# A change to a kernel

A Trainium2 kernel in raw Bass. Each change is traced through the code before it is run; then its result is given, and at the end why.

## The inputs

The reference program's inputs, by name, type and shape:

~~~text
x: float32 [50000, 64]
src: int32 [50000]
dst: int32 [50000]
edge_attr_64: float32 [50000, 64]
edge_type_64: int32 [50000]
L0_gnn_W: float32 [128, 256]
L0_gnn_att: float32 [1, 4, 128]
L0_gnn_bias: float32 [64]
L0_gnn_bn_gamma: float32 [4]
L0_gnn_bn_beta: float32 [4]
L2_gnn_rel_embed: float32 [64, 64]
L2_gnn_W: float32 [64, 64]
L3_gnn_W: float32 [64, 64]
L3_gnn_b: float32 [64]
L3_gnn_Wr: float32 [64, 64]
L3_gnn_br: float32 [64]
~~~

## The kernel

This version passes the check below. Parts that the changes do not touch are left out, as marked.

~~~python
import concourse.bass as bass
from concourse import mybir
from contextlib import ExitStack
P = 128
D = 64
N = 50000
TILES = 392
NPAD = TILES * P
K = 4
CHUNK = K * P
CHUNKS = TILES // K
LAST_REAL = N - (CHUNKS - 1) * CHUNK
# ... lines 13 to 19 left out
SORT_F = SORT_N // P
# ... lines 21 to 26 left out
LOG_TOP = 40.0
LN_EPS = 1e-5
SEGS = 32
SEG_LEN = NPAD // SEGS
STEPS = 2 * TILES
# ... lines 32 to 37 stand in the diff
fp32 = mybir.dt.float32
bf16 = mybir.dt.bfloat16
i32 = mybir.dt.int32
u32 = mybir.dt.uint32
ALU = mybir.AluOpType
ACT = mybir.ActivationFunctionType
AX = mybir.AxisListType.X
def gnn_kernel(nc, x, rec, src, dst, ident, w0, att, bias0, gamma, beta, samehead,
# ... lines 46 to 56 left out
    rec2 = dram("rec2", (NPAD, 2 * D + 2), i32)
    y2 = dram("y2", (NPAD, D))
    hop0 = dram("hop0", (NPAD, D))
    same_src = dram("same_src", (SORT_N,))
    sp_j = dram("sp_j", (CHUNKS, P, K * HEADS * D))
# ... lines 62 to 64 left out
    with ctx:
        def sb_in(c, name, shape, dt=fp32):
            return c.enter_context(nc.sbuf_tensor("sb_" + name, shape, dt))
        def ps_in(c, name, shape):
            return c.enter_context(nc.psum_tensor("ps_" + name, shape, fp32))
        def sem_in(c, name):
            return nc.alloc_semaphore(name=name)
        def sb(name, shape, dt=fp32):
            return sb_in(ctx, name, shape, dt)
        def sem(name):
            return ctx.enter_context(nc.semaphore(name))
        by_src = sb("by_src", [P, SORT_F, 3], i32)
        by_dst = sb("by_dst", [P, SORT_F], i32)
        type_of = sb("type_of", [P, TILES])
        inv_cnt = sb("inv_cnt", [P, TILES])
        inv_root = sb("inv_root", [P, TILES])
# ... lines 81 to 86 stand in the diff
        minus_half = sb("minus_half", [P, ROWS])
        ready = sem("ready")
        node_stack = ExitStack()
        node = [sb_in(node_stack, f"node{a}", [P, SORT_F + 2]) for a in range(2)]
        def await_in_loop(eng, semaphore, value):
            eng.wait_ge(semaphore, value)
            eng.sem_inc(ready, 1)
        def fresh(m, slots):
            return isinstance(m, int) and m < slots
        def pipeline(eng, count, parts, slots=2, peel_last=False):
            most = max(lag for _, lag in parts)
            low = (most + 2 * slots - 1) // slots * slots
            high = (count - 1 if peel_last else count) // slots * slots
            def straight(n):
                for f, lag in parts:
                    m = n - lag
                    if 0 <= m < count:
                        f(m, m % slots, m // slots, m < slots)
            for n in range(low):
                straight(n)
            with eng.Fori(low // slots, high // slots) as i:
                for r in range(slots):
                    for f, lag in parts:
                        s = (r - lag) % slots
                        f(i * slots + (r - lag), s, i + (r - lag - s) // slots, False)
            for n in range(high, count + most):
                straight(n)
        def times(s, slots):
            return (CHUNKS - s + slots - 1) // slots
        def rows_of(table, m, width=None):
            return table.rearrange("(c p k) f -> p c (k f)", p=P, k=ROWS)[:, bass.ds(m, 1), :]
# ... lines 118 to 135 left out
        def node_pass(kind, x_in, x_new, h_new):
# ... lines 137 to 139 left out
            with ExitStack() as c:
# ... lines 141 to 178 left out
                def _(sp):
# ... lines 180 to 205 left out
                    pipeline(sp, NCHUNKS, {"first": [(load, 0), (store_h, 6)],
# ... lines 207 to 215 left out
                def _(pool):
# ... lines 217 to 230 left out
                    def bias(m, s, h, first):
# ... lines 232 to 236 left out
                    if kind == "l2":
# ... lines 238 to 240 left out
                        pipeline(pool, NCHUNKS, [(norm_part, 3), (bias, 1)], ns)
                    else:
                        pipeline(pool, NCHUNKS, [(norm_part, 2)], ns)
                @block.vector
                def _(dve):
# ... lines 246 to 275 left out
                    def outputs(m, s, h, first):
# ... lines 277 to 280 left out
                        v.tensor_tensor(gn[s][:, :, :].rearrange("p (j b) f -> p j b f", b=2),
                                        o_now[:, :, 0, :].rearrange("p j (b f) -> p j b f", b=2),
                                        inv_root[:, bass.ds(m * ROWS, ROWS)].rearrange("p (j b o) -> p j b o", b=2, o=1).to_broadcast([P, ROWS // 2, 2, D]),
# ... lines 284 to 289 left out
                    if kind == "l2":
                        pipeline(dve, NCHUNKS, [(spread, 3), (finish_x, 1), (center, 1), (outputs, 6)], ns)
                    else:
                        pipeline(dve, NCHUNKS, [(spread, 2), (front, 0), (center, 0)], ns)
                @block.scalar
                def _(act):
                    def turn_y(m, s, h, first):
                        act.wait_ge(fs["yt"], m + 1)
                        if not fresh(m, 2):
                            act.wait_ge(fs["z"], m - 1)
                        nc.scalar.copy(yt[s % 2][:, :], ps_yt[:, 0:ROWS * D]).then_inc(fs["ytc"], 1)
                    def slope(m, s, h, first):
                        act.wait_ge(fs["z"], m + 1)
                        if not fresh(m, 2):
                            act.wait_ge(fs["lrelu"], m - 1)
                        nc.scalar.activation(tmp[s % 2][:, :, :].rearrange("p k f -> p (k f)"), ps_z[s % 2][:, 0:ROWS * D], ACT.Copy,
                                             scale=0.2).then_inc(fs["zs"], 1)
                    def square(m, s, h, first):
                        act.wait_ge(node_cent, base + m + 1)
                        if not fresh(m, len(sq)):
                            act.wait_ge(node_var, base + m + 1 - len(sq))
                        nc.scalar.activation(sq[s % len(sq)][:, :, :], cent[s][:, :, :], ACT.Square).then_inc(node_sq, 1)
                    def relu(m, s, h, first):
# ... lines 313 to 318 left out
                        nc.scalar.activation(hn[s][:, :, :], norm[s][:, :, :], ACT.Relu).then_inc(node_h, 1)
# ... lines 320 to 328 left out
                if kind == "l2":
                    @block.tensor
                    def _(pe):
# ... lines 332 to 356 left out
                        def last(m, s, h, first):
# ... lines 358 to 386 left out
        def hold(sp, lo, hi):
            for n in range(lo, hi):
                if n < CHUNKS:
                    if n >= FS:
                        sp.wait_ge(held_out[n % FS], 16 * (n // FS))
                    sp.dma_start(held[n % FS].bitcast(i32)[:, :, :], edges_of(rec, n)).then_inc(held_in[n % FS], 16)
                m = n - 3
                if 0 <= m < CHUNKS:
                    sp.wait_ge(held_got[m % FS], 16 * K * (m // FS + 1))
                    sp.dma_start(edges_of(rec2, m), held[m % FS].bitcast(i32)[:, :, :]).then_inc(held_out[m % FS], 16)
        def fetch(pool, lo, hi):
            for m in range(lo, hi):
                pool.wait_ge(held_in[m % FS], 16 * (m // FS + 1))
                for k in range(K):
                    pool.indirect_dma_start(held[m % FS][:, k, D:2 * D], None, h0,
                                            bass.IndirectOffsetOnAxis(far[:, m * K + k:m * K + k + 1], 0)).then_inc(held_got[m % FS], 16)
        with ExitStack() as c:
# ... lines 404 to 411 left out
            below = [sb_in(c, f"below{a}", [P, SORT_F]) for a in range(2)]
# ... lines 413 to 439 left out
            def _(sp):
                sp.dma_start(raw[0][:, :], src.rearrange("(p f) -> p f", p=P)).then_inc(loaded, 16)
                sp.dma_start(raw[1][:, :], dst.rearrange("(p f) -> p f", p=P)).then_inc(loaded, 16)
                sp.dma_start(eye[:, :], ident).then_inc(loaded, 16)
# ... lines 444 to 452 left out
            def _(dve):
                v = nc.vector
                done = [0, 0]
                def link(a, ins):
                    done[a] += 1
                    ins.then_inc(chain[a], 1)
                def after(a):
                    if done[a]:
                        dve.wait_ge(chain[a], done[a])
                dve.wait_ge(far_in, 16)
                v.tensor_scalar(far_parts[0][:, :], far[:, :], 7, 7, ALU.logical_shift_right, ALU.bitwise_and).then_inc(far_made, 1)
# ... lines 464 to 471 left out
                v.tensor_scalar(signs_t[:, 0:1], pidi[:, :], 1, None, ALU.logical_shift_right).then_inc(signed, 1)
# ... lines 473 to 476 left out
                for m in range(1, 8):
                    v.tensor_scalar(signs_i[:, m:m + 1], signs_t[:, 1:2], m - 1, 1, ALU.logical_shift_right,
# ... lines 479 to 484 left out
                for a in range(2):
                    link(a, v.tensor_scalar(below[a][:, :], raw[a][:, :], float(SPLIT), None, ALU.is_lt))
                    link(a, v.tensor_scalar(work[a][:, :], raw[a][:, :], -2.0, float(NEG_TOP + POS_OFF), ALU.mult, ALU.add))
                for a in range(2):
                    after(a)
                    link(a, v.tensor_tensor(work[a][:, :], work[a][:, :], below[a][:, :], ALU.mult))
                for a in range(2):
                    after(a)
                    link(a, v.scalar_tensor_tensor(high[a][:, :], raw[a][:, :], float(-POS_OFF), work[a][:, :],
# ... lines 494 to 497 left out
                for a in range(2):
                    after(a)
                    link(a, v.tensor_tensor(key[a][0].bitcast(i32)[:, :], high[a][:, :], payload[a][:, :], ALU.bitwise_or))
# ... lines 501 to 509 left out
                def stage(a, bit, last):
# ... lines 511 to 513 left out
                    for side, op in ((0, ALU.min), (1, ALU.max)):
                        ins = v.tensor_tensor(tv[:, :, side, :], sv[:, :, 0, :], sv[:, :, 1, :], op)
                        if last:
# ... lines 517 to 560 left out
                for a in range(2):
                    after(a)
                    bits = key[a][at[a]].bitcast(i32)
                    link(a, v.tensor_scalar(high[a][:, :], bits[:, :], 16, None, ALU.logical_shift_right))
                    link(a, v.tensor_scalar(raw[a][:, :], bits[:, :], 0xFFFF, None, ALU.bitwise_and))
                    link(a, v.memset(node[a][:, :], -1.0))
                for a in range(2):
                    after(a)
                    link(a, v.tensor_scalar(below[a][:, :], high[a][:, :], 32768.0, None, ALU.is_ge))
                    link(a, v.tensor_scalar(work[a][:, :], high[a][:, :], -2.0, float(NEG_TOP - POS_OFF), ALU.mult, ALU.add))
                for a in range(2):
                    after(a)
                    link(a, v.tensor_tensor(work[a][:, :], work[a][:, :], below[a][:, :], ALU.mult))
                for a in range(2):
                    after(a)
                    v.scalar_tensor_tensor(node[a][:, 1:SORT_F + 1], high[a][:, :], float(POS_OFF), work[a][:, :],
                                           ALU.add, ALU.add).then_inc(decoded[a], 1)
                def rows(a, to, of):
                    link(a, v.tensor_scalar(high_part[a][:, :], of, 7, 7, ALU.logical_shift_right, ALU.bitwise_and))
                    link(a, v.tensor_scalar(low_part[a][:, :], of, 127, 3, ALU.bitwise_and, ALU.logical_shift_left))
                    after(a)
                    link(a, v.tensor_tensor(high_part[a][:, :], high_part[a][:, :], low_part[a][:, :], ALU.bitwise_or))
                    link(a, v.tensor_scalar(top_part[a][:, :], of, 0x1FC00, None, ALU.bitwise_and))
# ... lines 584 to 600 left out
            def _(pe):
# ... lines 602 to 607 left out
                for k in range(FIRST_CROSS, 17):
                    for half in range(2):
                        n = 2 * (k - FIRST_CROSS) + half
                        for a in range(2):
# ... lines 612 to 615 left out
                            for j in range(4):
                                piece = s[:, j * P:(j + 1) * P] if half == 0 else \
                                    s.rearrange("p (q j) -> p j q", j=4)[:, j, :]
                                ins = nc.tensor.transpose(turned[a][:, j, :], piece, eye[:, :])
# ... lines 620 to 622 left out
                for n, (a, source, _, made) in enumerate(FINALS):
                    pe.wait_ge(decoded[a], made)
                    for j in range(4):
                        ins = nc.tensor.transpose(final[n][:, j, :], source[:, j * P:(j + 1) * P], eye[:, :])
# ... lines 627 to 652 left out
        with ExitStack() as c:
            c.enter_context(nc.cleanup_on_exit())
            HALF = STEPS // 2
            step_i = sb_in(c, "step_i", [P, STEPS], i32)
            step_no = sb_in(c, "step_no", [P, STEPS])
            lane_i = sb_in(c, "lane_i", [P, P], i32)
            tile_i = sb_in(c, "tile_i", [P, 4], i32)
            tile_no = sb_in(c, "tile_no", [P, 4])
# ... lines 661 to 666 stand in the diff
            picked = [[sb_in(c, f"picked{a}{j}", [P, STEPS]) for j in range(4)] for a in range(2)]
            below_end = [sb_in(c, f"below_end{a}", [P, STEPS]) for a in range(2)]
            ends = [sb_in(c, f"ends{a}", [P, 1]) for a in range(2)]
            all_ones = sb_in(c, "all_ones", [P, P])
            ei = [sb_in(c, f"ei{a}", [1, STEPS], i32) for a in range(2)]
            ni = [sb_in(c, f"ni{a}", [1, STEPS], i32) for a in range(2)]
            slot_i = [sb_in(c, f"slot_i{a}", [1, STEPS], i32) for a in range(2)]
            part_i = [sb_in(c, f"part_i{a}", [1, GROUPS // 2], i32) for a in range(2)]
            full_i = [sb_in(c, f"full_i{a}", [1, GROUPS // 2], i32) for a in range(2)]
            ps_tile = [ps_in(c, f"p_tile{a}", [P, 2, 512]) for a in range(2)]
# ... lines 677 to 689 left out
            def _(pool):
# ... lines 691 to 693 left out
                pool.iota(step_i[:, :], pattern=[[1, STEPS]], base=0, channel_multiplier=0).then_inc(p_made, 1)
                pool.iota(lane_i[:, :], pattern=[[1, P]], base=0, channel_multiplier=0).then_inc(p_made, 1)
                pool.memset(all_ones[:, :], 1.0).then_inc(p_made, 1)
                fetch(pool, FRONT, CHUNKS)
            @block.sync
            def _(sp):
                hold(sp, FRONT, CHUNKS + 3)
# ... lines 701 to 703 left out
            def _(dve):
                done = [0, 0]
                def link(a, ins):
                    done[a] += 1
                    ins.then_inc(p_dve[a], 1)
                def after(a):
                    dve.wait_ge(p_dve[a], done[a])
# ... lines 711 to 714 left out
                for a in sides:
                    after(a)
                    link(a, v.tensor_scalar(last_i[a][:, :], last_i[a][:, :], 7, None, ALU.logical_shift_right))
# ... lines 718 to 720 left out
                link(0, v.tensor_scalar(bound[:, :], pid[:, :], float(ROWS), None, ALU.mult))
                v.tensor_copy(lane[:, :], lane_i[:, :])
                for a in sides:
                    after(a)
                    link(a, v.tensor_copy(last[a][:, :], last_i[a][:, :]))
                for a in sides:
                    after(0)
                    after(a)
                    link(a, v.tensor_tensor(last[a][:, :], last[a][:, :], tile_no[:, :], ALU.add))
                for a in sides:
                    after(a)
                    link(a, v.tensor_scalar(past[a][:, :], step_no[:, :], last[a][:, 0:1], None, ALU.is_gt))
                for j in range(1, 4):
                    for a in sides:
                        after(a)
                        ins = v.scalar_tensor_tensor(past[a][:, :], step_no[:, :], last[a][:, j:j + 1], past[a][:, :], ALU.is_gt, ALU.add)
# ... lines 737 to 740 left out
                for a in sides:
                    dve.wait_ge(p_tile[a], 1)
                    tiles_now = ps_tile[a][:, :, 0:HALF]
# ... lines 744 to 748 left out
                    dve.sem_inc(p_taken[a], 1)
                for a in sides:
                    link(a, v.tensor_tensor(node_tile[a][:, :], step_no[:, :], edge_tile[a][:, :], ALU.subtract))
                for a in sides:
                    after(a)
                    link(a, v.tensor_scalar(below_end[a][:, :], node_tile[a][:, :], bound[:, 0:1], None, ALU.is_lt))
                    link(a, v.tensor_scalar(ei[a][:, :], edge_tile[a][0:1, :], float(TILES - 1), None, ALU.min))
# ... lines 756 to 762 left out
                for a in sides:
                    link(a, v.tensor_scalar(tables[a][:, :, 0:8], of_group(ei[a]), float(WIDE), None, ALU.mult))
                    link(a, v.tensor_scalar(slot_i[a][:, :], ni[a][:, :], RING - 1, None, ALU.bitwise_and))
                    link(a, v.tensor_copy(part_i[a][:, :], of_group(ei[a])[:, :, 7]))
                    link(a, v.tensor_scalar(full_i[a][:, :], of_group(ni[a])[:, :, 7], 3, None, ALU.logical_shift_right))
                for a in sides:
                    after(a)
                    link(a, v.tensor_scalar(tables[a][:, :, 12:20], of_group(slot_i[a]), float(P), None, ALU.mult))
                    link(a, v.tensor_scalar(tables[a][:, :, 8], part_i[a][:, :], -1.0, float(TILES), ALU.mult, ALU.add))
                    link(a, v.tensor_scalar(tables[a][:, :, 9], full_i[a][:, :], -1.0, float(NCHUNKS), ALU.mult, ALU.add))
                for a in sides:
                    dve.wait_ge(p_key[a], 1)
                    for h in range(2):
                        link(a, v.scalar_tensor_tensor(near_key[a][:, (1 - h) * HALF:(2 - h) * HALF][:, ::-1],
                                                       node_tile[a][:, h * HALF:(h + 1) * HALF], float(P), ps_key[a][:, h, 0:HALF],
                                                       ALU.mult, ALU.subtract))
# ... lines 779 to 784 stand in the diff
            def _(pe):
                pe.wait_ge(p_made, 6)
                for a in range(2):
                    pe.wait_ge(p_past[a], 1)
                    for h in range(2):
                        ins = nc.tensor.matmul(ps_tile[a][:, h, 0:HALF], all_ones[:, :], past[a][:, h * HALF:(h + 1) * HALF],
# ... lines 791 to 795 left out
                        for h in range(2):
                            ins = nc.tensor.matmul(ps_key[a][:, h, 0:HALF], node[a][:, 1 + j * P:1 + (j + 1) * P],
                                                   picked[a][j][:, h * HALF:(h + 1) * HALF], start=(j == 0), stop=(j == 3))
                    ins.then_inc(p_key[a], 1)
# ... lines 800 to 805 stand in the diff
        with ExitStack() as c:
            c.enter_context(nc.cleanup_on_exit())
            cat = [sb_in(c, f"cat{s}", [P, K, 3 * D + 2]) for s in range(GS)]
            ends_row = [sb_in(c, f"ends_row{s}", [P, 4, K], i32) for s in range(GS)]
            xsrc = sb_in(c, "xsrc", [P, CHUNK])
# ... lines 811 to 820 left out
            ps_side = [ps_in(c, f"side{q}", [P, K, HEADS * D]) for q in range(2)]
# ... lines 822 to 843 left out
            def _(sp):
# ... lines 845 to 849 left out
                def store(m, s, h, first):
                    await_in_loop(sp, a_soft[1], m + 1)
                    sp.dma_start(sp_j[bass.ds(m, 1), :, :].rearrange("o p e -> (o p) e"),
                                 soft[s][:, :, :].rearrange("p k e -> p (k e)")).then_inc(sp_out[s], 16)
                def store_row(m, s, h, first):
                    await_in_loop(sp, a_lrow, m + 1)
                    sp.dma_start(logits[:, bass.ds(m * CHUNK, CHUNK)].rearrange("h (k p) -> k h p", k=K), lrow[s][:, :]).then_inc(lg_out[s], 16)
                pipeline(sp, CHUNKS, [(store, 0), (store_row, 2)], GS)
# ... lines 858 to 861 left out
            def _(pool):
                for m in range(CHUNKS):
# ... lines 864 to 868 left out
                    for k in range(K):
                        pool.indirect_dma_start(cat[s].bitcast(i32)[:, k, D:3 * D + 2], None, rec2,
                                                bass.IndirectOffsetOnAxis(by_src[:, m * K + k, EDGE:EDGE + 1], 0)).then_inc(rec_in[s], 16)
                    for k in range(K):
                        pool.indirect_dma_start(cat[s][:, k, 0:D], None, h0,
                                                bass.IndirectOffsetOnAxis(by_src[:, m * K + k, SRC:SRC + 1], 0)).then_inc(rec_in[s], 16)
            @block.tensor
            def _(pe):
                pe.wait_ge(a_const, 80)
                def turn(q):
                    def part(m, s, h, first):
                        await_in_loop(pe, rec_in[s], h * (32 * K) + 32 * K)
                        if not fresh(m, 1):
                            await_in_loop(pe, a_side[q], m)
                        for k in range(K):
                            ins = nc.tensor.transpose(ps_in_side[q][:, k * P:(k + 1) * P], cat[s][:, k, q * D:(q + 2) * D], eye[:, :])
                        ins.then_inc(a_turned[q], 1)
                    return part
                def project(q):
                    def part(m, s, h, first):
                        await_in_loop(pe, a_side[q], m + 1)
                        if not fresh(m, 1):
# ... lines 891 to 896 left out
                def logit(m, s, h, first):
                    await_in_loop(pe, a_alpha, m + 1)
                    if not fresh(m, 1):
                        await_in_loop(pe, a_lrow, m)
                    nc.tensor.transpose(ps_logit[:, :], alpha[s % 2][:, :], eye[:, :]).then_inc(a_logit, 1)
                pipeline(pe, CHUNKS, [(project(0), 1), (turn(0), 0), (project(1), 2), (turn(1), 1), (logit, 4)], GS)
            @block.scalar
            def _(act):
                nc.scalar.preload_act_table_set("natural_log_exp_and_others")
                def sides(m, s, h, first):
                    act.wait_ge(a_turned[0], m + 1)
                    if not fresh(m, 1):
                        act.wait_ge(a_proj[0], m)
                    nc.scalar.copy(xsrc[:, :], ps_in_side[0][:, :]).then_inc(a_side[0], 1)
                def exp_log(q):
                    def part(m, s, h, first):
                        act.wait_ge(a_proj[q], m + 1)
                        if not fresh(m, 1):
# ... lines 915 to 917 left out
                        if not fresh(m, 1):
                            act.wait_ge(a_soft[q], m)
                        nc.scalar.activation(logd[q][:, :, :], expd[q][:, :, :], ACT.Ln, bias=1.0).then_inc(a_log[q], 1)
                    return part
                def keep(m, s, h, first):
                    act.wait_ge(rec_in[s], h * (32 * K) + 32 * K)
                    act.wait_ge(a_rows, m * 5 + 5)
                    ends_of = cat[s].bitcast(i32)
                    nc.scalar.copy(by_src[:, bass.ds(m * K, K), DST], ends_row[s][:, 2, :])
                    nc.scalar.copy(type_of[:, bass.ds(m * K, K)], ends_of[:, :, 3 * D + 1]).then_inc(a_kept, 1)
# ... lines 928 to 932 left out
                pipeline(act, CHUNKS, [(logit_row, 5), (exp_log(0), 1), (sides, 0), (exp_log(1), 2), (keep, 1)], GS)
            @block.vector
            def _(dve):
                def side(m, s, h, first):
# ... lines 937 to 955 left out
                def logit_of(m, s, h, first):
                    dve.wait_ge(a_att[0], m + 1)
                    dve.wait_ge(a_att[1], m + 1)
                    if not fresh(m, 2):
# ... lines 960 to 962 left out
                def rows(m, s, h, first):
# ... lines 964 to 966 left out
                    of = cat[s].bitcast(i32)[:, :, 3 * D]
                    r = ends_row[s]
                    v.tensor_scalar(r[:, 0, :], of, 7, 7, ALU.logical_shift_right, ALU.bitwise_and).then_inc(a_rows, 1)
                    v.tensor_scalar(r[:, 1, :], of, 127, 3, ALU.bitwise_and, ALU.logical_shift_left).then_inc(a_rows, 1)
                    dve.wait_ge(a_rows, m * 5 + 2)
                    v.tensor_tensor(r[:, 0, :], r[:, 0, :], r[:, 1, :], ALU.bitwise_or).then_inc(a_rows, 1)
                    v.tensor_scalar(r[:, 3, :], of, 0x1FC00, None, ALU.bitwise_and).then_inc(a_rows, 1)
# ... lines 974 to 978 left out
                pipeline(dve, CHUNKS, [(rows, 0), (choose(0), 1), (choose(1), 2), (logit_of, 3), (side, 1)], GS)
        share_stack = ExitStack()
        share = sb_in(share_stack, "share", [P, TILES, HEADS])
        with ExitStack() as c:
# ... lines 983 to 1042 left out
            def _(pe):
                for j in range(4):
                    w = min(P, TILES - j * P)
                    ins = nc.tensor.transpose(ps_t[0:w, j, :], type_of[:, j * P:j * P + w], eye[:, :])
# ... lines 1047 to 1052 left out
                for n in range(4):
                    pe.wait_ge(m_to_pe, 2 * n + 3)
                    nc.tensor.transpose(ps_r[:, 0:P], col[:, 8:9], eye[:, :])
                    nc.tensor.transpose(ps_r[:, P:2 * P], col[:, 9:10], eye[:, :]).then_inc(m_from_pe, 1)
# ... lines 1057 to 1059 left out
                for g in range(4):
                    for h in range(HEADS):
                        ins = nc.tensor.transpose(ps_share[g][:, h, 0:QUARTER], turned[:, g, h, :], eye[0:QUARTER, 0:QUARTER])
                    ins.then_inc(m_shares, 1)
            @block.scalar
            def _(act):
# ... lines 1066 to 1074 left out
                do(s3[:, :], s2[:, :], ACT.Ln, bias=1.0)
# ... lines 1076 to 1078 left out
                do(s3[:, :], s2[:, :], ACT.Ln, bias=1.0)
# ... lines 1080 to 1084 left out
            def _(dve):
# ... lines 1086 to 1090 left out
                def to_act(n=1):
                    for _ in range(n):
                        dve.sem_inc(m_to_act, 1)
                        cnt["a"] += 1
                        dve.wait_ge(m_from_act, cnt["a"])
                def to_pe():
                    dve.sem_inc(m_to_pe, 1)
# ... lines 1098 to 1106 left out
                dve.sem_inc(m_first, 1)
# ... lines 1108 to 1112 left out
                dve.sem_inc(m_first, 1)
# ... lines 1114 to 1123 left out
                def scan(o, keep, add, op1, n, reverse):
# ... lines 1125 to 1132 left out
                    for h in range(HEADS):
# ... lines 1134 to 1137 left out
                        to, of = ((0, SEGS - 1), (1, SEGS)) if reverse else ((1, SEGS), (0, SEGS - 1))
                        op(v.tensor_copy(stretches(3, *to, r=False), stretches(2, *of, r=False)))
# ... lines 1140 to 1151 left out
                scan(s4, contn, s1, ALU.add, 3, True)
                op(v.tensor_scalar(s4[:, :], s4[:, :], 1e-16, None, ALU.add))
                op(v.reciprocal(s2[:, :], s4[:, :]))
                op(v.scalar_tensor_tensor(z[:, :], s3[:, :], 1.0 / HEADS, s2[:, :], ALU.mult, ALU.mult))
                dve.sem_inc(m_done, 1)
# ... lines 1157 to 1169 stand in the diff
                if name == "msg":
                    SJ = 3
                    sj = [sb_in(c, f"sj{s}", [P, K, HEADS, D]) for s in range(SJ)]
                    pair = [sb_in(c, f"pair{u}", [P, K, 2, D]) for u in range(2)]
                    bias_b = sb_in(c, "bias_b", [P, D])
# ... lines 1175 to 1179 left out
                ring = ps_in(c, f"ring_{name}", [P, RING, P])
                s_blank = sem_in(c, f"{name}_blank")
                s_in = [sem_in(c, f"{name}_in{s}") for s in range(LANDS)]
                s_landed = sem_in(c, f"{name}_landed")
# ... lines 1184 to 1189 stand in the diff
                if name in ("mean", "att", "hop1"):
                    x_in = [sb_in(c, f"x_in_{name}{s}", [P, ROWS, D]) for s in range(XS)]
                if name == "msg":
                    x_in = ob
                if name in ("msg", "mean", "att", "hop1"):
# ... lines 1195 to 1222 left out
                if name == "mean":
                    part = [sb_in(c, f"x_part{u}_{name}", [P, 2 * ROWS, 6]) for u in range(2)]
                    tiny = {n: sb_in(c, f"x_{n}_{name}", [P, 2 * ROWS]) for n in
                            ("gap", "sum", "both", "mu", "gap2", "dev", "var", "ra", "ta", "sa", "rb", "tb", "sb", "rc", "tc", "sc", "rstd")}
                    half_bits = sb_in(c, f"x_half_bits_{name}", [P, 2 * ROWS], i32)
                    guess = sb_in(c, f"x_guess_{name}", [P, 2 * ROWS], i32)
# ... lines 1229 to 1232 left out
                def _(pool):
                    if name == "mean":
# ... lines 1235 to 1240 left out
                    if name == "msg":
                        def load_rows(n):
                            pool.dma_start(sj[n % SJ][:, :, :, :].rearrange("p k h f -> p (k h f)"), sp_j[CHUNKS - 1 - n]).then_inc(s_sj[n % SJ], 16)
                        for n in range(SJ):
                            load_rows(n)
                        for n in range(CHUNKS + 2):
                            if n < CHUNKS:
                                m = CHUNKS - 1 - n
                                pool.wait_ge(s_sj[n % SJ], 16 * (n // SJ + 1))
                                now = sj[n % SJ][:, :, :, :].rearrange("p k h f -> p (k h) f")
                                pool.tensor_tensor(now, now, share[:, m * K:(m + 1) * K, :].rearrange("p k (h o) -> p (k h) o", o=1)
                                                   .to_broadcast([P, K * HEADS, D]), ALU.mult).then_inc(s_share, 1)
                            if 0 <= n - 1 < CHUNKS:
# ... lines 1254 to 1259 left out
                            if 0 <= n - 2 < CHUNKS:
                                o = n - 2
                                m = CHUNKS - 1 - o
# ... lines 1263 to 1265 left out
                            if 0 <= n - 1 and n - 1 + SJ < CHUNKS:
                                pool.wait_ge(s_pair, n)
                                load_rows(n - 1 + SJ)
                        return
# ... lines 1270 to 1277 stand in the diff
                            landed(n - LAG)
                    for n in range(TILES - LAG, TILES):
                        landed(n)
# ... lines 1281 to 1300 stand in the diff
                @block.tensor
                def _(pe):
                    pe.wait_ge(s_blank, 2 if name == "mean" else 1)
                    for b in range(RING // 4):
                        ins = nc.tensor.matmul(ring[:, 4 * b:4 * b + 4, :].rearrange("p a f -> p (a f)"), blank[:, 0:P], blank[:, :],
                                               start=True, stop=True)
                    ins.then_inc(s_empty if name == "msg" else s_clear, 2)
                    if name == "att":
                        pe.wait_ge(s_top, 2)
                        nc.tensor.transpose(ps_top[0:1, 0:P], top[:, 1:2], eye[:, :]).then_inc(s_row, 1)
# ... lines 1311 to 1316 stand in the diff
                        _, at = nc.values_load_multi_w_load_instructions(
                            step_table[side][0:1, bass.ds(g * REGS + lo, hi - lo)], engines=(mybir.EngineType.PE,), min_val=0,
                            max_val=TILES * WIDE, skip_runtime_bounds_check_because="the plan bounds each entry")
                        return at
                    def step(g, s, h, first):
                        at = read(g, 0, 12)
                        to = read(g, 12, 20)
                        if kept is None:
# ... lines 1325 to 1330 stand in the diff
                            nc.tensor.matmul(slots[:, bass.ds(slot, width)], hot[2 * s + k // 4][:, k % 4, :], flat[:, bass.ds(of, width)],
                                             start=False, stop=False, skip_group_check=True).then_inc(s_step, 1)
                    pipeline(pe, GROUPS // 2, [(step, 0)], HB // 2)
                @block.vector
                def _(dve):
                    v.memset(blank[:, :], 0.0).then_inc(s_blank, 1)
                    ends = {}
                    def complete(m):
                        if m % 4 == 3 or m == NCHUNKS - 1:
                            _, four = nc.values_load_multi_w_load_instructions(
                                chunk_end[side][0:1, m - m % 4:m - m % 4 + 4], engines=(mybir.EngineType.DVE,), min_val=0, max_val=STEPS,
                                skip_runtime_bounds_check_because="a count of steps")
                            ends.update({m - m % 4 + i: e for i, e in enumerate(four)})
                        await_in_loop(dve, s_step, nc.s_assert_within(ends[m], 1, STEPS))
# ... lines 1345 to 1381 left out
                    if not normed:
                        for n in range(NCHUNKS):
# ... lines 1384 to 1388 left out
                            if name == "hop0":
# ... lines 1390 to 1401 left out
                    def link(ins):
                        done[0] += 1
                        ins.then_inc(s_tiny, 1)
                    def after():
                        dve.wait_ge(s_tiny, done[0])
                    def spread_over(t, o):
                        return t[:, o * ROWS:(o + 1) * ROWS].rearrange("p (k o) -> p k o", o=1).to_broadcast([P, ROWS, D])
                    for u in range((NCHUNKS + 1) // 2 if name == "msg" else 0):
# ... lines 1410 to 1440 left out
                        link(v.tensor_scalar(half.bitcast(i32), var.bitcast(i32), 1, None, ALU.logical_shift_right))
                        after()
                        link(v.tensor_scalar(first_root.bitcast(i32), half.bitcast(i32), ROOT_GUESS, None, ALU.add))
                        after()
                        root, four = first_root, 1.0
                        for r in range(3):
                            link(v.reciprocal(back[r][:, 0:n], root))
                            after()
                            link(v.scalar_tensor_tensor(more[r][:, 0:n], back[r][:, 0:n], four, var, ALU.mult, ALU.mult))
# ... lines 1450 to 1452 left out
                            root, four = roots[r], four * 4.0
# ... lines 1454 to 1465 left out
                    for u in range((NCHUNKS + 1) // 2 if name == "mean" else 0):
# ... lines 1467 to 1504 left out
                        link(v.tensor_scalar(half_bits[:, 0:n], tiny["var"].bitcast(i32)[:, 0:n], 1, None, ALU.logical_shift_right))
# ... lines 1506 to 1508 left out
                        root, four = guess.bitcast(fp32)[:, 0:n], 1.0
                        for r in "abc":
                            link(v.reciprocal(t["r" + r], root))
                            after()
                            link(v.scalar_tensor_tensor(t["t" + r], t["var"], four, t["r" + r], ALU.mult, ALU.mult))
# ... lines 1514 to 1516 left out
                            root, four = t["s" + r], four * 4.0
# ... lines 1518 to 1531 left out
                def _(sp):
# ... lines 1533 to 1536 left out
                    def load(n):
# ... lines 1538 to 1542 left out
                        sp.dma_start(flat_of(x_in[n % XS]), rows_of({"msg": x, "mean": x1, "att": h2, "hop1": x3}[name], NCHUNKS - 1 - n)).then_inc(s_x_in[n % XS], 16)
                    if name != "hop0":
                        for n in range(XS):
                            load(n)
                    for n in range(NCHUNKS):
# ... lines 1548 to 1550 left out
                        sp.dma_start(rows_of({"msg": x1, "mean": x2, "att": y2, "hop0": hop0, "hop1": out}[name], m), flat_of(ob[s])).then_inc(s_ob_out[s], 16)
                        if name in ("mean", "att", "hop1") and n + XS < NCHUNKS:
                            load(n + XS)
                        if normed and (n % 2 or n == NCHUNKS - 1):
                            for o in range(n - n % 2, n + 1):
                                await_in_loop(sp, s_h, o + 1)
                                sp.dma_start(rows_of({"msg": h1, "mean": h2}[name], NCHUNKS - 1 - o), flat_of(hn[o % XS])).then_inc(s_h_out[o % XS], 16)
# ... lines 1558 to 1569 left out
        with ExitStack() as c:
# ... lines 1571 to 1574 left out
            hot = [sb_in(c, f"b_hot{s}", [D, CHUNK]) for s in range(2)]
# ... lines 1576 to 1596 left out
            def _(sp):
                sp.dma_start(rel_sb[:, :], rel).then_inc(b_rel, 16)
                def load(m, s, h, first):
                    if not first:
                        await_in_loop(sp, b_hot, m + 1 - HS)
                    sp.dma_start(ty[s][:, :], types_row.rearrange("t p -> (t p)")[bass.ds(m * CHUNK, CHUNK)].rearrange("(o e) -> o e", o=1).to_broadcast([D, CHUNK])).then_inc(b_ty[s], 16)
                pipeline(sp, CHUNKS, [(load, 0)], HS)
            @block.gpsimd
            def _(pool):
                def landed(n):
                    pool.wait_ge(b_in[n % LANDS], 16 * (n // LANDS + 1))
                    pool.sem_inc(b_landed, 1)
                n = 0
                for m in range(CHUNKS):
                    if m >= HS:
                        pool.wait_ge(b_pre, m + 1 - HS)
                    for end, of in ((hs[m % HS], SRC), (kept, DST)):
                        for t in range(m * K, (m + 1) * K):
                            pool.indirect_dma_start(end[:, t % K if of == SRC else t, 0:D], None, h2,
                                                    bass.IndirectOffsetOnAxis(by_src[:, t, of:of + 1], 0)).then_inc(b_in[n % LANDS], 16)
# ... lines 1617 to 1637 left out
            def _(dve):
                def types(m, s, h, first):
# ... lines 1640 to 1642 left out
                    v.tensor_scalar(hot[s % 2][:, :], ty[s][:, :], pid[0:D, 0:1], None, ALU.is_equal).then_inc(b_hot, 1)
                def gated(m, s, h, first):
# ... lines 1645 to 1650 left out
                    v.tensor_reduce(scores[:, bass.ds(m * K, K)], prod[s % 2][:, :, :], AX, ALU.add).then_inc(b_score, 1)
# ... lines 1652 to 1657 left out
                dve.wait_ge(b_row, CHUNKS)
            @block.scalar
            def _(act):
# ... lines 1661 to 1665 left out
                def power(m, s, h, first):
                    act.wait_ge(b_score, m + 1)
                    nc.scalar.activation(kept[:, bass.ds(m * K, K), D], scores[:, bass.ds(m * K, K)], ACT.Exp).then_inc(b_power, 1)
# ... lines 1669 to 1719 left out
~~~

## The check

Each version is built for the chip and then run in the instruction-level simulator with its race detector on. The run must end, and the outputs must be finite and agree with the reference within bounds. A version can fail by a data race, a semaphore race, a deadlock, NaN or inf, wrong values, a read of memory that it has not written, or a refusal by the build. The simulator fills memory that was never written with NaN and refuses most reads of bytes that still belong to an earlier tile. The race detector takes semaphore waits and drains, with what follows from them, as order. Queue order serves between TensorE's matmuls and transposes, except in the row-tile case below; on another engine it does not order a compute instruction's write after an earlier compute instruction's read, whatever the distance. It also counts as data races, when nothing orders them, two engines on one PSUM bank and 32-partition quadrant, reads included; two matmuls from different row tiles of one tiling mode into one bank and quadrant; and two Pool instructions in which different Q7 cores both read or both write the same 16 partitions, the cores being counted from each operand's start partition. A wait on an engine's compute instruction covers its earlier compute instructions. Most reads of SBUF or PSUM bytes last written under another tensor's name are refused, padding included.

## Change 1, to the kernel above

~~~diff
--- before.py
+++ after.py
@@ -32,6 +32,7 @@
 GROUPS = STEPS // 4
 REGS = 20
 RING = 16
+PACE = 3
 WIDE = D + 1
 ROOT_GUESS = float(0x1FBD1DF5)
 EDGE, SRC, DST = range(3)
@@ -81,6 +82,7 @@
         near_key = [sb(f"near_key{a}", [P, STEPS]) for a in range(2)]
         step_table = [sb(f"step_table{a}", [1, GROUPS // 2 * REGS], i32) for a in range(2)]
         chunk_end = [sb(f"chunk_end{a}", [1, 64], i32) for a in range(2)]
+        pace = sb("pace", [1, P], i32)
         lane = sb("lane", [P, P])
         eye = sb("eye", [P, P])
         pid = sb("pid", [P, 1])
@@ -661,6 +663,7 @@
             last_i = [sb_in(c, f"last_i{a}", [P, 4], i32) for a in range(2)]
             last = [sb_in(c, f"last{a}", [P, 4]) for a in range(2)]
             bound = sb_in(c, "bound", [P, 1])
+            pace_parts = [sb_in(c, f"pace_part{n}", [1, P], i32) for n in range(2)]
             past = [sb_in(c, f"past{a}", [P, STEPS]) for a in range(2)]
             edge_tile = [sb_in(c, f"edge_tile{a}", [P, STEPS]) for a in range(2)]
             node_tile = [sb_in(c, f"node_tile{a}", [P, STEPS]) for a in range(2)]
@@ -779,6 +782,11 @@
                 for a in sides:
                     dve.wait_ge(p_turned[a], 1)
                     link(a, v.tensor_scalar(chunk_end[a][:, :], ps_tile[a][0:1, 0, 0:64], -1.0, float(STEPS), ALU.mult, ALU.add))
+                link(1, v.tensor_scalar(pace_parts[0][:, :], ps_tile[1][0:1, 1, 0:P], -1.0, float(STEPS - 1), ALU.mult, ALU.add))
+                after(1)
+                link(1, v.tensor_scalar(pace_parts[1][:, 0:CHUNKS], pace_parts[0][:, 0:CHUNKS], 3, None, ALU.logical_shift_right))
+                after(1)
+                link(1, v.tensor_scalar(pace[:, 0:CHUNKS], pace_parts[1][:, 0:CHUNKS], 1.0, 1.0, ALU.mult, ALU.add))
                 for a in sides:
                     after(a)
             @block.tensor
@@ -800,6 +808,8 @@
                 for a in range(2):
                     pe.wait_ge(p_ends[a], 1)
                     pe.wait_ge(p_taken[a], 1)
+                    if a == 1:
+                        nc.tensor.transpose(ps_tile[a][0:1, 1, 0:P], last[a][:, 3:4], eye[:, :])
                     nc.tensor.transpose(ps_tile[a][0:1, 0, 0:P], ends[a][:, 0:1], eye[:, :]).then_inc(p_turned[a], 1)
         front_stack.close()
         node_stack.close()
@@ -1157,13 +1167,14 @@
         def sum_by(side, name, table=None, kept=None):
             width = D if name in ("msg", "hop0", "hop1") else WIDE
             normed = name in ("msg", "mean")
-            HB = 4
+            HB = 8 if name in ("mean", "hop0", "hop1") else 4
+            DS = HB // 2
             XS = 4
             LANDS = LAG + 2
             with ExitStack() as c:
                 c.enter_context(nc.cleanup_on_exit())
                 rows = sb_in(c, f"rows_{name}", [P, TILES, WIDE]) if kept is None else kept
-                dist = [sb_in(c, f"dist_{name}{s}", [P, 4, P]) for s in range(2)]
+                dist = [sb_in(c, f"dist_{name}{s}", [P, 4, P]) for s in range(DS)]
                 hot = [sb_in(c, f"hot_{name}{s}", [P, 4, P]) for s in range(HB)]
                 blank = sb_in(c, f"blank_{name}", [P, 4 * P])
                 ob = [sb_in(c, f"ob_{name}{s}", [P, ROWS, D]) for s in range(XS)]
@@ -1184,6 +1195,7 @@
                 s_dist = sem_in(c, f"{name}_dist")
                 s_hot = sem_in(c, f"{name}_hot")
                 s_step = sem_in(c, f"{name}_step")
+                s_walk = sem_in(c, f"{name}_walk")
                 s_clear = sem_in(c, f"{name}_clear")
                 s_ob = sem_in(c, f"{name}_ob")
                 s_ob_out = [sem_in(c, f"{name}_ob_out{s}") for s in range(XS)]
@@ -1270,8 +1282,17 @@
                     def landed(n):
                         pool.wait_ge(s_in[n % LANDS], 16 * (n // LANDS + 1))
                         pool.sem_inc(s_landed, 1)
+                    four = {}
                     for n in range(TILES):
                         t = TILES - 1 - n
+                        below = t // 4 + PACE - 1
+                        if t % 4 == 3 and below < CHUNKS - 1:
+                            if below // 4 not in four:
+                                _, now = nc.values_load_multi_w_load_instructions(
+                                    pace[0:1, below // 4 * 4:below // 4 * 4 + 4], engines=(mybir.EngineType.Pool,), min_val=0,
+                                    max_val=STEPS, skip_runtime_bounds_check_because="a count of groups")
+                                four = {below // 4: now}
+                            await_in_loop(pool, s_walk, nc.s_assert_within(four[below // 4][below % 4], 1, STEPS // 8 + 1))
                         pool.indirect_dma_start(rows[:, t, 0:D], None, table,
                                                 bass.IndirectOffsetOnAxis(by_dst[:, t:t + 1], 0)).then_inc(s_in[n % LANDS], 16)
                         if n >= LAG:
@@ -1281,20 +1302,20 @@
                 @block.scalar
                 def _(act):
                     def apart(g, s, h, first):
-                        if not fresh(g, 2):
-                            act.wait_ge(s_hot, g - 1)
+                        if not fresh(g, DS):
+                            act.wait_ge(s_hot, g + 1 - DS)
                         for k in range(4):
-                            ins = nc.scalar.activation(dist[s % 2][:, k, :], lane[:, :], ACT.Abs, bias=near_key[side][:, bass.ds(g * 4 + k, 1)])
+                            ins = nc.scalar.activation(dist[s % DS][:, k, :], lane[:, :], ACT.Abs, bias=near_key[side][:, bass.ds(g * 4 + k, 1)])
                         ins.then_inc(s_dist, 1)
                     def match(g, s, h, first):
                         act.wait_ge(s_dist, g + 1)
                         if not first:
                             act.wait_ge(s_step, g * 4 + 4 - 4 * HB)
-                        nc.scalar.activation(hot[s][:, :, :], dist[s % 2][:, :, :], ACT.Relu, bias=1.0, scale=-1.0).then_inc(s_hot, 1)
+                        nc.scalar.activation(hot[s][:, :, :], dist[s % DS][:, :, :], ACT.Relu, bias=1.0, scale=-1.0).then_inc(s_hot, 1)
                     if name == "att":
                         act.wait_ge(s_most, 1)
                         nc.scalar.activation(top_row[:, 1:2], top_row[:, 0:1], ACT.Exp).then_inc(s_power, 1)
-                    pipeline(act, GROUPS, [(match, 1), (apart, 0)], HB)
+                    pipeline(act, GROUPS, [(match, DS - 1), (apart, 0)], HB)
                     if name == "mean":
                         act.wait_ge(s_h, NCHUNKS)
                         nc.scalar.activation(inv_root[:, :], inv_cnt[:, :], ACT.Sqrt).then_inc(s_root, 1)
@@ -1311,6 +1332,7 @@
                         pe.wait_ge(s_edge, 2)
                         pe.wait_ge(s_power, 1)
                         nc.tensor.matmul(ps_top[:, 256:257], ones_row[:, :], top_row[:, 1:2], start=True, stop=True).then_inc(s_row, 1)
+                    pe.sem_inc(s_walk, 1)
                     flat = rows[:, :, :].rearrange("p t f -> p (t f)")
                     slots = ring[:, :, :].rearrange("p a f -> p (a f)")
                     def read(g, lo, hi):
@@ -1325,6 +1347,7 @@
                             await_in_loop(pe, s_landed, nc.s_assert_within(at[8], 1, TILES))
                         await_in_loop(pe, s_clear, nc.s_assert_within(at[9], 1, NCHUNKS))
                         await_in_loop(pe, s_hot, g * 2 + 2)
+                        pe.sem_inc(s_walk, 1)
                         for k in range(8):
                             of = nc.s_assert_within(at[k], 0, (TILES - 1) * WIDE, skip_runtime_bounds_check_because="a tile's place")
                             slot = nc.s_assert_within(to[k], 0, (RING - 1) * P, skip_runtime_bounds_check_because="a slot's place")
~~~

### Trace

1. The diff, hunk by hunk.
- `PACE = 3`, a constant.
- `pace`, SBUF [1, 128] i32, alive for the whole kernel.
- `pace_parts[0..1]`, SBUF [1, 128] i32, planning block.
- Three DVE instructions on chain `p_dve[1]`: read `ps_tile[1][0:1, 1, 0:P]`, write `pace_parts[0]`, `pace_parts[1][:, 0:98]`, `pace[:, 0:98]`.
- A PE transpose of `last[1][:, 3:4]` into `ps_tile[1][0:1, 1, 0:P]`, before the one that increments `p_turned[1]`.
- `HB` 8 for mean, hop0, hop1; `DS = HB // 2`; `dist` gets DS buffers, `hot` HB.
- New semaphore `s_walk`.
- Pool gather loop loads four `pace` entries at a time and waits on `s_walk`.
- ACT `apart` and `match` use DS; lag of `match` becomes DS − 1.
- PE increments `s_walk` once before the loop and once per `step`.

2. The new transpose. `ps_tile[a]` is [128, 2, 512] fp32, so index 1 is the second bank. Input [128, 1], output [1, 128], fp32, as in the neighbouring `ends` transpose. Is `last[1]` complete? DVE writes it by `tensor_tensor(last[a], last[a], tile_no, ALU.add)`, and the `past` instructions follow behind `after(a)`. PE earlier ran `pe.wait_ge(p_past[a], 1)`. The increment of `p_past` is left out; `ins` at line 736 is the instruction that builds `past`, and a wait on a DVE instruction covers its earlier ones. Can the write hit the bank while DVE reads `tiles_now = ps_tile[a][:, :, 0:HALF]`? `pe.wait_ge(p_taken[a], 1)` stands directly before it, and `dve.sem_inc(p_taken[a], 1)` follows those reads; lines 744 to 748 are left out. `tiles_now` spans both banks, so that one signal covers bank 1 as well as bank 0.

3. The DVE read of that bank comes after `dve.wait_ge(p_turned[a], 1)` for a = 1. That increment rides on the second transpose. The Trainium skill, PSUM — Partial Sum Buffer, states that matmuls start and complete in program order, so the first transpose has landed. All 128 columns were written. One PSUM input, i32 output to SBUF, the form of the `chunk_end` line. The shift is i32 to i32; each `after(1)` separates write from read, and the closing `after(a)` covers `pace`.

4. Which `pace` bytes does Pool read? `CHUNKS` = 98, so columns 0 to 97 are written. `below = t // 4 + 2`, taken when `t % 4 == 3 and below < 97`.
- t = 391, 387, 383: below = 99, 98, 97, no wait.
- t = 379: below = 96. `below // 4` = 24, so the load is `pace[0:1, 96:100]`.
- t = 375: below = 95, load 92:96. t = 3: below = 2, in the group 0:4 already loaded at t = 7.

Columns 98 and 99 are read at n = 12 and no printed line writes them: the only writer is `tensor_scalar(pace[:, 0:CHUNKS], ...)`. Only entry 0 of those four is used, but the load instruction covers all four words. Does the passing code excuse this? Its analogous load of `chunk_end[side][0:1, m - m % 4:m - m % 4 + 4]` reads a tensor written in full, `chunk_end[a][:, :]`, 64 columns; the diff implies about 49 chunks (392 tiles over ROWS). Every word it loads is written, so it gives no cover. `pace` is allocated at the top among the kernel-long tensors, so those 8 bytes were never written under its name. This read of unwritten memory happens on every schedule, in the first `sum_by` that runs the gather loop; msg returns before it. Whether the register loads are checked like engine reads, the Trainium skill does not say; the check counts a read of unwritten memory as failure.

5. Meaning of `pace`. `last[1][p, j]` is the last node tile of an edge tile plus its number; column 3 of partition p is taken as edge tile 4p + 3, though the lines that fill `tile_no` are left out. `past` counts tiles with `step_no > last`, so `last` is the final forward step of that tile. The walk runs reversed (`[:, ::-1]`), so 783 − last is the first reversed step using it. Then `pace[p]` = ((783 − last) >> 3) + 1. With last between 0 and 783 the value is 1 to 98, inside `s_assert_within(..., 1, 99)`.

6. Can Pool and PE deadlock? `s_walk` is 1 at the start and g + 2 once step g has passed its waits. Let G = (783 − last) >> 3 for chunk c + 2. Pool, before gathering chunk c, waits for G + 1, which step G − 1 gives (or the first increment when G = 0). Step G − 1 ends before the first use of tile 4(c + 2) + 3, so it needs tiles 4c + 12 and above landed: `at[8]` ≤ 392 − (4c + 12) = 380 − 4c. At the wait n = 388 − 4c, and `landed` has run up to n − 1 − LAG, so `s_landed` = 388 − 4c − LAG. This suffices when LAG ≤ 8. LAG is defined in lines left out. For c = 94: Pool has issued 12 gathers, `s_landed` = 12 − LAG, need at most 4. The name `kept` path and which side each call uses are also left out; `pace` is built from side 1, matching `by_dst`. A hang is possible only for LAG above 8.

7. Semaphore race on `s_walk`? One engine increments it, by 1, in sequencer order; it guards no data, since `rows` has a place per tile. The waits are monotone thresholds met by one definite increment. Values reach 99.

8. ACT pipeline, HB = 8, DS = 4, lag 3. Trip n issues `match(n − 3)` then `apart(n)`. `apart(4)` waits `s_hot ≥ 1`, given by `match(0)`, the reader of `dist[0]`, issued at n = 3. `apart(100)` waits 97 = `match(96)`, slot 100 % 4 = 96 % 4 = 0. `s % DS` equals g % 4 because 4 divides 8. `match(8)` waits `s_step ≥ 32 + 4 − 32 = 4`, the four matmuls that read `hot[0]`. `low` = (3 + 15) // 8 × 8 = 16, `high` = 196 // 8 × 8 = 192; the first loop `match` has m = 13, past `first`. The tail runs n = 192 to 198 and ends at `match(195)`. For HB = 4 the formulas reduce to the old ones.

9. PE pipeline, slots 4, count 98: `low` = 4, `high` = 96. `hot[2 * s + k // 4]` runs 0 to 7 and equals (2g + k // 4) % 8, the slot ACT fills. `s_hot ≥ 2g + 2` covers both. The loop body now holds four steps of 20 loaded values; the register budget cannot be formed from the printed lines.

10. Space. Each `dist` or `hot` buffer is 2 KiB per partition: 6 more, 12 KiB, plus 512 bytes for `pace`. `rows` is 392 × 65 × 4 = 101,920 bytes. The remaining allocations are partly left out, so no total can be formed.

11. Weighing. The planning additions and both pipelines close. A refusal for space or registers and a hang for large LAG are possible but rest on unseen lines. The load `pace[0:1, 96:100]` at t = 379 reads two words that nothing writes, on every schedule, at the first paced wait. The forecast is a failure by a read of unwritten memory; a pass remains possible if register loads are not checked, since the two values go unused.

Verdict before the run: it reads memory that it has not written, or goes out of bounds (chance of passing: 33 in 100).

### Result

The version read memory that it had not written, or went out of bounds.

~~~text
RuntimeError: Attempt to read data for sbuf tensor sb_pace (id: 17) accessed memory that's partially uninitialized
~~~

## Trying a fix

Step 4 found it: `sb_pace` is written in columns 0 to 97, yet the Pool load at t = 379 takes `pace[0:1, 96:100]`, hence "partially uninitialized". Words 98 and 99 need values inside the load's 0 to `STEPS` range; a zero fill supplies them without trusting the padding partitions of `last[1]`.

~~~diff
--- before.py
+++ after.py
@@ -788,4 +788,5 @@
                 after(1)
                 link(1, v.tensor_scalar(pace[:, 0:CHUNKS], pace_parts[1][:, 0:CHUNKS], 1.0, 1.0, ALU.mult, ALU.add))
+                link(1, v.memset(pace[:, CHUNKS:P], 0))
                 for a in sides:
                     after(a)
~~~

The fill writes columns 98 to 127, disjoint from the 98 computed ones, so every four-word load is covered and the closing `after(a)` waits for it. No space is added, and `p_dve[1]` gains one increment that `done[1]` counts. The main risk is a fault hidden so far: a hang of the paced gathers if `LAG` exceeds 8, or a race in the deeper `hot` and `dist` rings. Both pipelines close on paper, so a pass is favoured. Chance of passing: 77 in 100.

The patched version passed the check.

The pass confirms that every word of the paced loads is now written and that the rest of the change runs to its end; the patched version was not run on a chip. The patch only quiets the check: the waits compare the same values as before. The try's "need values inside the load's 0 to `STEPS` range" is too strong: the load skips the runtime bounds check, and entries 98 and 99 are never used.

## Why change 1 failed

The rule comes from the message: the simulator checks a register load over every word it covers, used or not. Before the change there was no `pace`, and the similar load reads `chunk_end`, whose 64 columns are all written. By the code, only the checker objects: the read stays inside the tensor, and columns 98 and 99 are never used, because only `below` ≤ 96 reaches `await_in_loop` (chip not run).

The trace in hindsight. Step 4 decided it, and its arithmetic holds. The result settles the doubt in steps 4 and 11: register loads are checked. The failing version built, which closes the register and space doubts of steps 9 and 10. The patched version keeps the same waits and ran to its end in the simulator, so the hang of step 6 did not arise there. Steps 2, 5 and 6 rested on left-out lines (`p_past`, `p_taken`, `tile_no`, `LAG`), and the 49 chunks of step 4 were inferred.

To carry over. When a change loads a table into registers in aligned groups, compare the end of the highest group loaded with the last column that the writer's slice covers. A written length that is not a multiple of the group size can leave that group partly unwritten, even if the extra entries are never used.
